# A change to a kernel

A Trainium2 kernel in Tile for eight cores. Each change is traced through the code before it is run; then its result is given, and at the end why.

## The inputs

From the reference program:

~~~python
kernel_name = 'mk_adj_resnorm_d2_adj_512_904aca'
~~~

The reference program's inputs, by name, type and shape, before any split over the cores:

~~~text
x: bfloat16 [128, 128, 512]
adj: bfloat16 [128, 128]
L0_gnn_Wq: bfloat16 [512, 512]
L0_gnn_bq: bfloat16 [512]
L0_gnn_Wk: bfloat16 [512, 512]
L0_gnn_bk: bfloat16 [512]
L0_gnn_Wv: bfloat16 [512, 512]
L0_gnn_bv: bfloat16 [512]
L0_gnn_Wo: bfloat16 [512, 512]
L0_gnn_bo: bfloat16 [512]
L1_gnn_Wq: bfloat16 [512, 512]
L1_gnn_bq: bfloat16 [512]
L1_gnn_Wk: bfloat16 [512, 512]
L1_gnn_bk: bfloat16 [512]
L1_gnn_Wv: bfloat16 [512, 512]
L1_gnn_bv: bfloat16 [512]
~~~

## The kernel

This version passes the check below.

~~~python
from contextlib import ExitStack
import concourse.bass as bass
from concourse import mybir
from concourse.libnrt import PhysicalAddress, get_dma_mask_from_physical, logical_to_physical_core_id
from concourse.masks import make_identity
AF = mybir.ActivationFunctionType
ALU = mybir.AluOpType
BF = mybir.dt.bfloat16
F32 = mybir.dt.float32
POOL = mybir.EngineType.Pool
SP = mybir.EngineType.SP
NB = 16
PHASES = [(0, 0, 2), (0, 2, 2), (1, 0, 2), (0, 4, 2), (1, 2, 2), (0, 6, 2), (1, 4, 2), (0, 8, 2), (1, 6, 2), (0, 10, 2), (1, 8, 2), (0, 12, 2), (1, 10, 2), (0, 14, 2), (1, 12, 2), (1, 14, 1), (1, 15, 1)]
COUNTS = {"pj": 2, "S": 2, "tp": 2, "U": 2, "xT": 5, "QT": 5, "KT": 5, "v": 14, "P": 4, "PM": 4, "O": 3, "OT": 2, "xc": 6, "y": 3, "st": 4}
LOOK = 1.5
GN = 256
PIECES = [(0, 2), (2, 2), (4, 2), (6, 2), (8, 2), (10, 2), (12, 2), (14, 1), (15, 1)]
NSB = 8
R_MIN, R_MAX = 1e-30, 1e30
LAT = 180
FW = 2
SELF = {"PE": 0, "ACT": 125, "DVE": 125, "POOL": 60}
def input_shard_spec():
    return {}
def rank0_of(arm):
    base = arm.logical - arm.logical % 8
    return logical_to_physical_core_id(base, arm.node_id_4)
class Op:
    __slots__ = ("eng", "durs", "dur", "fn", "deps", "acq", "rel", "prio", "start", "end", "ready", "seq")
class Planner:
    def __init__(self, pools):
        self.ops = []
        self.pools = pools
        self.slot_of = {}
        self.multi = {}
    def op(self, eng, dur, fn, deps=(), acq=(), rel=(), prio=0.0, ready=0.0):
        o = Op()
        o.durs = {eng: dur} if isinstance(eng, str) else dict(zip(eng, dur))
        o.eng = o.dur = None
        o.fn, o.deps, o.acq, o.rel, o.prio = fn, [d for d in deps if d], acq, rel, prio
        o.start = o.end = None
        o.ready = ready
        o.seq = len(self.ops)
        self.ops.append(o)
        return o
    def release_after(self, key, ops):
        self.multi[key] = list(ops)
    def plan(self):
        free = {p: [(0.0, i) for i in range(n)] for p, n in self.pools.items()}
        pool_of = {}
        eng_free = {}
        todo = {}
        for o in self.ops:
            for e in o.durs:
                todo.setdefault(e, []).append(o)
                eng_free[e] = 0.0
        for v in todo.values():
            v.sort(key=lambda o: (o.prio, o.seq))
        left = len(self.ops)
        def earliest(o, e):
            t = max(eng_free[e], o.ready)
            for d in o.deps:
                if d.end is None:
                    return None
                t = max(t, d.end + (SELF[e] if d.eng == e else LAT))
            need = {}
            for p, _ in o.acq:
                need[p] = need.get(p, 0) + 1
            for p, n in need.items():
                if len(free[p]) < n:
                    return None
                t = max(t, sorted(free[p])[n - 1][0])
            return t
        while left:
            best = None
            for e, lst in todo.items():
                cands = []
                for o in lst[:200]:
                    t = earliest(o, e)
                    if t is None:
                        continue
                    if len(o.durs) > 1:
                        other = min(max(t, eng_free[x]) + o.durs[x] for x in o.durs if x != e)
                        if other < t + o.durs[e]:
                            continue
                    cands.append((t, o))
                if not cands:
                    continue
                tmin = min(c[0] for c in cands)
                t, o = min((c for c in cands if c[0] <= tmin + 30), key=lambda c: (c[1].prio, c[1].seq))
                if best is None or t < best[0]:
                    best = (t, o, e)
            if best is None:
                raise RuntimeError("planner deadlock")
            t, o, e = best
            o.eng, o.dur = e, o.durs[e]
            o.start, o.end = t, t + o.dur
            eng_free[e] = o.end
            for p, k in o.acq:
                free[p].sort()
                _, n = free[p].pop(0)
                self.slot_of[k] = n
                pool_of[k] = p
            for k in o.rel:
                free[pool_of[k]].append((o.end + LAT, self.slot_of[k]))
            for k in [k for k, v in self.multi.items() if o in v]:
                if all(x.end is not None for x in self.multi[k]):
                    free[pool_of[k]].append((max(x.end for x in self.multi.pop(k)) + LAT, self.slot_of[k]))
            for x in o.durs:
                todo[x].remove(o)
            left -= 1
        return sorted(self.ops, key=lambda o: (o.start, o.seq))
def kernel(tc, ins, outs):
    nc = tc.nc
    out = outs[0]
    with ExitStack() as es:
        cpool = es.enter_context(tc.tile_pool(name="const", bufs=1))
        ppool = es.enter_context(tc.psum_pool(name="ps", bufs=1))
        recv = []
        for k, (i0, n) in enumerate(PIECES):
            if i0 < NB - NSB:
                recv.append(nc.dram_tensor(f"recv{k}", [7, 128, n, 512], BF)[:, :, :, :].rearrange("r p i d -> p r i d"))
            else:
                w = n * 512 + (FW if k == len(PIECES) - 1 else 0)
                recv.append(cpool.tile([128, 7, w], BF, name=f"recv{k}")[:])
        last = len(PIECES) - 1
        nc.gpsimd.memset(recv[last][:, :, 512:512 + FW], 1.0)
        cc = es.enter_context(tc.collective(replica_groups=[list(range(8))], shared_outs=recv, sems=len(PIECES)))
        def sb(name, shape, dt=BF):
            return cpool.tile(shape, dt, name=name)
        xs_all = sb("xs", [128, NB * 512 + FW])
        xs = xs_all[:, 0:NB * 512].rearrange("p (i d) -> p i d", d=512)
        okf = xs_all[:, NB * 512:NB * 512 + 1]
        last = len(PIECES) - 1
        rflag = recv[last][:, :, 512:513]
        nc.gpsimd.memset(xs_all[:, NB * 512:NB * 512 + FW], 1.0)
        x_in = ins["x"]
        pid = nc.sync.partition_id()
        W = {}
        for l in range(2):
            for n in ("Wq", "Wk", "Wv") + (("Wo",) if l == 0 else ()):
                W[l, n] = sb(f"w{l}{n}", [128, 4, 512])
        def load_w(l, n, eng):
            eng.dma_start(out=W[l, n][:], in_=ins[f"L{l}_gnn_{n}"][:, :].rearrange("(c p) n -> p c n", p=128))
        def load_x(i, n, eng):
            eng.dma_start(out=xs[:, i:i + n, :], in_=x_in[bass.ds(pid * NB + i, n)].rearrange("b p d -> p b d"))
        adj = sb("adj", [128, 128])
        bcol = sb("bcol", [128, 3, 4])
        bo_b = sb("bo_b", [128, 512])
        bv1_b = sb("bv1_b", [128, 512])
        wz = sb("wz", [128, 512])
        nc.vector.memset(wz[:], 0.0)
        def load_b(i, n):
            nc.sync.dma_start(out=bcol[:, i, :], in_=ins[n][:].rearrange("(c p) -> p c", p=128))
        for c in range(4):
            nc.scalar.dma_start(out=W[0, "Wv"][:, c, :], in_=ins["L0_gnn_Wv"][c * 128:(c + 1) * 128, :])
        load_x(0, 1, nc.sync)
        load_x(1, 1, nc.sync)
        load_x(2, 1, nc.sync)
        load_x(3, 1, nc.sync)
        load_b(0, "L0_gnn_bq")
        load_w(0, "Wq", nc.sync)
        load_w(0, "Wk", nc.scalar)
        nc.scalar.dma_start(out=adj[:], in_=ins["adj"][:, :])
        load_b(2, "L0_gnn_bv")
        load_w(0, "Wo", nc.sync)
        load_x(4, 4, nc.sync)
        nc.sync.dma_start(out=bo_b[:], in_=ins["L0_gnn_bo"][:].unsqueeze(0).broadcast_to([128, 512]))
        load_b(1, "L1_gnn_bq")
        nc.sync.dma_start(out=bv1_b[:], in_=ins["L1_gnn_bv"][:].unsqueeze(0).broadcast_to([128, 512]))
        for n in ("Wq", "Wk", "Wv"):
            load_w(1, n, nc.sync)
        load_x(8, 4, nc.sync)
        load_x(12, 4, nc.sync)
        nc.scalar.preload_act_table_set("natural_log_exp_and_others")
        ident = sb("ident", [128, 128])
        make_identity(nc, ident[:])
        bqs = sb("bqs", [128, 2, 4], F32)
        eps = sb("eps", [128, 1], F32)
        nc.gpsimd.memset(eps[:], 1e-5)
        RI = sb("RI", [128, 2 * NB, 8], F32)
        bvw = sb("bvw", [128, 4, 128])
        c0 = sb("c0", [128, 512])
        mk = [sb(f"mk{l}", [128, 128]) for l in range(2)]
        adjT = sb("adjT", [128, 128])
        SH = {
            "pj": lambda i: ppool.tile([128, 512], F32, name=f"pj{i}"),
            "S": lambda i: ppool.tile([128, 4, 128], F32, name=f"S{i}"),
            "tp": lambda i: ppool.tile([128, 4, 128], BF, name=f"tp{i}"),
            "U": lambda i: ppool.tile([128, 4, 65], F32, name=f"U{i}"),
            "xT": lambda i: sb(f"xT{i}", [128, 4, GN]),
            "QT": lambda i: sb(f"QT{i}", [128, 4, GN]),
            "KT": lambda i: sb(f"KT{i}", [128, 4, GN]),
            "v": lambda i: sb(f"v{i}", [128, 8, 65]),
            "P": lambda i: sb(f"P{i}", [128, 4, 128]),
            "PM": lambda i: sb(f"PM{i}", [128, 4, 128]),
            "O": lambda i: sb(f"O{i}", [128, 512]),
            "OT": lambda i: sb(f"OT{i}", [128, 4, 128]),
            "xc": lambda i: sb(f"xc{i}", [128, 512]),
            "y": lambda i: sb(f"y{i}", [128, 512]),
            "st": lambda i: sb(f"st{i}", [128, 12], F32),
        }
        tiles = {p: [mk_(i) for i in range(COUNTS[p])] for p, mk_ in SH.items()}
        for v in tiles["v"]:
            nc.gpsimd.memset(v[:, :, 64:65], 1.0)
        P = Planner(COUNTS)
        def T(*key):
            return tiles[key[0]][P.slot_of[key]]
        def evac(e, dst, src):
            if e == "ACT":
                nc.scalar.activation(dst, src, AF.Copy)
            else:
                nc.vector.tensor_copy(dst, src)
        def A(*key):
            return (key[0], key)
        def warm(n):
            t = T("pj", "warm")
            for _ in range(n):
                nc.tensor.matmul(t[:], lhsT=wz[:, 0:128], rhs=wz[:], start=True, stop=True)
        warm_op = P.op("PE", 2600, lambda: warm(6), acq=[A("pj", "warm")], prio=-9)
        P.op("PE", 900, lambda: warm(3), deps=[warm_op], rel=[("pj", "warm")], prio=-2.995)
        T_LOAD = {0: 2800, 1: 4500, 2: 4900, 3: 5300}
        for i in range(4, 16):
            T_LOAD[i] = 13000 if i < 8 else (20500 if i < 12 else 22000)
        T_W = {(0, "Wv"): 3700, (0, "Wq"): 7200, (0, "Wk"): 8800, (0, "Wo"): 11000, (1, "Wq"): 16000, (1, "Wk"): 17500, (1, "Wv"): 19000}
        def prep_dve():
            nc.vector.tensor_scalar_mul(bqs[:, 0, :], bcol[:, 0, :], 0.125)
        def prep_dve1():
            nc.vector.tensor_scalar_mul(bqs[:, 1, :], bcol[:, 1, :], 0.125)
        o_bqs = P.op("DVE", 100, prep_dve, prio=-2.5, ready=6000)
        P.op("DVE", 100, prep_dve1, prio=1, ready=16000)
        def prep_adj():
            t = T("tp", "adj")
            nc.tensor.transpose(t[:, 0, :], adj[:], ident[:])
        o_adjT = P.op("PE", 100, prep_adj, acq=[A("tp", "adj")], prio=-3, ready=9500)
        def prep_mask():
            t = T("tp", "adj")
            nc.vector.tensor_scalar(mk[0][:], t[:, 0, :], 1.0, None, ALU.is_equal)
            nc.vector.tensor_scalar(mk[1][:], t[:, 0, :], 0.0, None, ALU.not_equal)
        o_mask = P.op("DVE", 300, prep_mask, deps=[o_adjT], rel=[("tp", "adj")], prio=-5)
        def prep_bvw():
            nc.vector.tensor_copy(bvw[:], bcol[:, 2, :].unsqueeze(2).broadcast_to([128, 4, 128]))
        o_bvw = P.op("DVE", 400, prep_bvw, prio=0.1, ready=10000)
        def c0_pe():
            p = T("pj", "c0")
            for c in range(4):
                nc.tensor.matmul(p[:], lhsT=bvw[:, c, :], rhs=W[0, "Wo"][:, c, :], start=c == 0, stop=c == 3)
        o_c0p = P.op("PE", 1052, c0_pe, deps=[o_bvw], acq=[A("pj", "c0")], prio=0.2, ready=T_W[0, "Wo"])
        def c0_dve():
            nc.vector.tensor_tensor(c0[:], T("pj", "c0")[:], bo_b[:], ALU.add)
        o_c0 = P.op("DVE", 602, c0_dve, deps=[o_c0p], rel=[("pj", "c0")], prio=-5)
        x_ready = {}
        def plan_proj(ph, l, i0, n, base):
            N = n * 128
            xk, qk, kk = ("xT", ph), ("QT", ph), ("KT", ph)
            units = [("x", b) for b in range(n)]
            vs = [("v", b) for b in range(n)]
            if base is None:
                units += vs
            m = 4 // n
            for dc in range(0, 4, m):
                units += [("q", tuple(range(dc, dc + m))), ("k", tuple(range(dc, dc + m)))]
            if base is not None:
                units += vs
            ev = {}
            pes = []
            res = {"q": [], "k": [], "v": []}
            nu = len(units)
            for ui, (kind, a) in enumerate(units):
                pr = base + n * ui / nu if base is not None else -3 + 0.01 * ui
                if kind == "x":
                    tk = ("tp", "x", ph, a)
                    def f(a=a, tk=tk):
                        t = T(*tk)
                        for c in range(4):
                            nc.tensor.transpose(t[:, c, :], xs[:, i0 + a, c * 128:(c + 1) * 128], ident[:])
                    def g(eng, a=a, tk=tk):
                        evac(eng, T(*xk)[:, :, a * 128:(a + 1) * 128], T(*tk)[:])
                    o = P.op("PE", 270, f, deps=[x_ready.get(i0 + a)] if l == 1 else [warm_op], acq=[A(*tk)], prio=pr, ready=T_LOAD[i0 + a] if l == 0 else 0)
                    e = P.op(("DVE", "ACT"), (335, 480), g, deps=[o], acq=[A(*xk)] if a == 0 else [], rel=[tk], prio=pr - 1)
                    if a > 0:
                        e.deps.append(ev["x", 0])
                    ev["x", a] = e
                elif kind in "qk":
                    pk = ("pj", kind, ph, a)
                    w = W[l, "W" + kind]
                    def f(a=a, pk=pk, w=w):
                        p = T(*pk)
                        for dc in a:
                            d0 = (dc - a[0]) * N
                            for c in range(4):
                                nc.tensor.matmul(p[:, d0:d0 + N], lhsT=w[:, c, dc * 128:(dc + 1) * 128], rhs=T(*xk)[:, c, 0:N], start=c == 0, stop=c == 3)
                    o = P.op("PE", len(a) * 4 * N * 0.514, f, deps=[ev["x", b] for b in range(n)], acq=[A(*pk)], prio=pr, ready=T_W[l, "W" + kind])
                    pes.append(o)
                    key = qk if kind == "q" else kk
                    na = len(a)
                    def view(dst, na=na):
                        return dst.rearrange("p (a t) -> p a t", a=na)
                    engs, durs = ("ACT", "DVE"), (55 + na * N * 0.833, 70 + na * N * 1.04)
                    if kind == "q" and na == 1:
                        engs, durs = ("ACT", "DVE"), (145 + N * 0.833, 130 + N * 1.04)
                        def g(eng, a=a, pk=pk):
                            if eng == "ACT":
                                nc.scalar.activation(T(*qk)[:, a[0], 0:N], T(*pk)[:, 0:N], AF.Identity, bias=bqs[:, l, a[0]:a[0] + 1], scale=0.125)
                            else:
                                nc.vector.tensor_scalar(T(*qk)[:, a[0], 0:N], T(*pk)[:, 0:N], 0.125, bqs[:, l, a[0]:a[0] + 1], ALU.mult, ALU.add)
                    elif kind == "q":
                        engs, durs = ("DVE",), (70 + na * N * 1.04,)
                        def g(a=a, pk=pk, view=view):
                            nc.vector.scalar_tensor_tensor(T(*qk)[:, a[0]:a[-1] + 1, 0:N], view(T(*pk)[:]), 0.125, bqs[:, l, a[0]:a[-1] + 1].unsqueeze(2).broadcast_to([128, len(a), N]), ALU.mult, ALU.add)
                    else:
                        def g(eng, a=a, pk=pk, view=view):
                            evac(eng, T(*kk)[:, a[0]:a[-1] + 1, 0:N], view(T(*pk)[:, 0:len(a) * N]))
                    deps = [o] + ([o_bqs] if kind == "q" else [])
                    if res[kind]:
                        deps.append(res[kind][0])
                    e = P.op(engs, durs, g, deps=deps, acq=[A(*key)] if not res[kind] else [], rel=[pk], prio=pr - 1)
                    res[kind].append(e)
                else:
                    pk = ("pj", "v", ph, a)
                    vk = ("v", ph, a)
                    def f(a=a, pk=pk):
                        p = T(*pk)
                        for c in range(4):
                            nc.tensor.matmul(p[:], lhsT=T(*xk)[:, c, a * 128:(a + 1) * 128], rhs=W[l, "Wv"][:, c, :], start=c == 0, stop=c == 3)
                    def g(eng, a=a, pk=pk, vk=vk):
                        evac(eng, T(*vk)[:, :, 0:64], T(*pk)[:].rearrange("p (h d) -> p h d", h=8))
                    o = P.op("PE", 1052, f, deps=[ev["x", a]], acq=[A(*pk)], prio=pr, ready=T_W[l, "Wv"])
                    pes.append(o)
                    e = P.op(("ACT", "DVE"), (480, 605), g, deps=[o], acq=[A(*vk)], rel=[pk], prio=pr - 1)
                    res["v"].append(e)
            P.release_after(xk, pes)
            return res
        done_upto = [0]
        row_done = {}
        def plan_item(ph, l, i0, n, b, idx, pres):
            i = i0 + b
            it = (ph, b)
            last = b == n - 1
            ts = slice(b * 128, (b + 1) * 128)
            qk, kk, vk = ("QT", ph), ("KT", ph), ("v", ph, b)
            sk = [("S", it, t) for t in range(2)]
            def s_pe():
                for dc in range(4):
                    for t in range(2):
                        r = slice(t * 64, t * 64 + 64)
                        nc.tensor.matmul(T(*sk[t])[:, dc, :], lhsT=T(*kk)[r, dc, ts], rhs=T(*qk)[r, dc, ts], start=True, stop=True)
            o_s = P.op("PE", 375, s_pe, deps=pres["q"] + pres["k"], acq=[A(*k) for k in sk], rel=[qk, kk] if last else [], prio=idx)
            xck = ("xc", it)
            add = c0 if l == 0 else bv1_b
            def xc_pool():
                nc.gpsimd.tensor_tensor(T(*xck)[:], xs[:, i, :], add[:], ALU.add)
            o_xc = P.op("POOL", 1110, xc_pool, deps=[o_c0] if l == 0 else [x_ready[i]], acq=[A(*xck)], prio=idx, ready=T_LOAD[i])
            ok = ("O", it)
            norms = []
            for t in range(2):
                pk, mkk, uk = ("P", it, t), ("PM", it, t), ("U", it, t)
                def ex(t=t, pk=pk):
                    nc.scalar.activation(T(*pk)[:], T(*sk[t])[:], AF.Exp)
                o_e = P.op("ACT", 490, ex, deps=[o_s], acq=[A(*pk)], rel=[sk[t]], prio=idx)
                def mm(t=t, pk=pk, mkk=mkk):
                    nc.vector.tensor_tensor(T(*mkk)[:], T(*pk)[:], mk[l][:].unsqueeze(1).broadcast_to([128, 4, 128]), ALU.mult)
                o_m = P.op("DVE", 340, mm, deps=[o_e, o_mask], acq=[A(*mkk)], rel=[pk], prio=idx)
                def av(t=t, mkk=mkk, uk=uk):
                    U = T(*uk)
                    for j in range(4):
                        nc.tensor.matmul(U[:, j, :], lhsT=T(*mkk)[:, j, :], rhs=T(*vk)[:, 2 * j + t, :], start=True, stop=True)
                o_av = P.op("PE", 133, av, deps=[o_m, pres["v"][b]], acq=[A(*uk)], rel=[mkk] + ([vk] if t == 1 else []), prio=idx - 2)
                def rec(t=t, uk=uk):
                    nc.vector.reciprocal(RI[:, l * NB + i, t * 4:t * 4 + 4], T(*uk)[:, :, 64])
                o_rec = P.op("DVE", 90, rec, deps=[o_av], prio=idx - 1)
                rec_ops.setdefault((l, i), []).append(o_rec)
                def nrm(t=t, uk=uk):
                    U = T(*uk)
                    ri = RI[:, l * NB + i, t * 4:t * 4 + 4]
                    Ov = T(*ok)[:].rearrange("p (j t d) -> p t j d", t=2, d=64)
                    nc.vector.tensor_tensor(Ov[:, t], U[:, :, 0:64], ri.unsqueeze(2).broadcast_to([128, 4, 64]), ALU.mult)
                norms.append(P.op("DVE", 335, nrm, deps=[o_rec] + ([] if t == 0 else [norms[0]]), acq=[A(*ok)] if t == 0 else [], rel=[uk], prio=idx - 1))
            yk, stk = ("y", it), ("st", it)
            if l == 0:
                tk, otk, wk = ("tp", "o", it), ("OT", it), ("pj", "o", it)
                def ot():
                    t = T(*tk)
                    for c in range(4):
                        nc.tensor.transpose(t[:, c, :], T(*ok)[:, c * 128:(c + 1) * 128], ident[:])
                o_ot = P.op("PE", 270, ot, deps=norms, acq=[A(*tk)], rel=[ok], prio=idx - 2)
                def ote(eng):
                    evac(eng, T(*otk)[:], T(*tk)[:])
                o_ote = P.op(("DVE", "ACT"), (335, 480), ote, deps=[o_ot], acq=[A(*otk)], rel=[tk], prio=idx - 1)
                def wo():
                    p = T(*wk)
                    for c in range(4):
                        nc.tensor.matmul(p[:], lhsT=T(*otk)[:, c, :], rhs=W[0, "Wo"][:, c, :], start=c == 0, stop=c == 3)
                o_wo = P.op("PE", 1052, wo, deps=[o_ote], acq=[A(*wk)], rel=[otk], prio=idx - 2, ready=T_W[0, "Wo"])
                def yy():
                    nc.vector.tensor_tensor(T(*yk)[:], T(*wk)[:], T(*xck)[:], ALU.add)
                o_y = P.op("DVE", 602, yy, deps=[o_wo, o_xc], acq=[A(*yk)], rel=[wk, xck], prio=idx - 1)
            else:
                def yy():
                    nc.vector.tensor_tensor(T(*yk)[:], T(*ok)[:], T(*xck)[:], ALU.add)
                o_y = P.op("DVE", 340, yy, deps=norms + [o_xc], acq=[A(*yk)], rel=[ok, xck], prio=idx - 1)
            def bn():
                nc.vector.bn_stats(T(*stk)[:, 0:6], T(*yk)[:])
            o_bn = P.op("DVE", 602, bn, deps=[o_y], acq=[A(*stk)], prio=idx - 1)
            def bna():
                nc.vector.bn_aggr(T(*stk)[:, 6:8], T(*stk)[:, 0:6])
            o_bn = P.op("DVE", 75, bna, deps=[o_bn], prio=idx - 1)
            def rstd():
                st = T(*stk)
                nc.scalar.activation(st[:, 8:9], st[:, 7:8], AF.Ln, bias=eps[:])
                nc.scalar.activation(st[:, 9:10], st[:, 8:9], AF.Exp, scale=-0.5)
            o_r = P.op("ACT", 520, rstd, deps=[o_bn], prio=idx - 2)
            def ln():
                st = T(*stk)
                nc.vector.tensor_scalar(xs[:, i, :], T(*yk)[:], st[:, 6:7], st[:, 9:10], ALU.subtract, ALU.mult)
            o_ln = P.op("DVE", 330, ln, deps=[o_r], rel=[yk, stk], prio=idx - 1)
            if l == 0:
                x_ready[i] = o_ln
            else:
                row_done[i] = o_ln
        def store_own(i0, n):
            nc.sync.dma_start(out=out[i0:i0 + n].rearrange("b p d -> p b d"), in_=xs[:, i0:i0 + n, :])
        def rank0_take(k, incs):
            i0, n = PIECES[k]
            cc.wait_inc(cc.sems[k], incs, acquire=[recv[k]])
            for j in range(n):
                src = recv[k][:, :, j, :] if i0 < NB - NSB else recv[k][:, :, j * 512:(j + 1) * 512]
                nc.sync.dma_start(out=out.rearrange("(r i) p d -> i p r d", r=8)[i0 + j][:, 1:8, :], in_=src)
        def exchange(k):
            i0, n = PIECES[k]
            store_own(i0, n)
            for arm in tc.SwitchCoreId([POOL, SP]):
                rank = arm.logical % 8
                d = rank0_of(arm)
                dpa = PhysicalAddress.from_phys(d, node_id=arm.node_id_4)
                if rank == 0:
                    base = arm.logical - arm.logical % 8
                    incs = sum(bin(get_dma_mask_from_physical(logical_to_physical_core_id(base + r, arm.node_id_4), d)).count("1") for r in range(1, 8))
                    if k == 0:
                        cc.wait_entry_barrier(synchronizes=recv)
                    rank0_take(k, incs)
                else:
                    src = xs[:, i0:i0 + n, :] if i0 < NB - NSB else xs_all[:, i0 * 512:(i0 + n) * 512 + (FW if k == last else 0)]
                    cc.remote_dma(
                        recv[k][:, rank - 1], src,
                        remote_sem=cc.sems[k], pid=dpa.pnc, routing_id=dpa.rid,
                        dma_engine_mask=get_dma_mask_from_physical(arm.pa.phys, d))
        scr = [sb(f"scr{j}", [128, 2 * NB, 8], F32) for j in range(2)]
        okc = sb("okc", [128, 4], F32)
        rec_ops = {}
        def check(dst, l, i0, n):
            v = RI[:, l * NB + i0:l * NB + i0 + n, :]
            a_, b_ = scr[0][:, 0:n, :], scr[1][:, 0:n, :]
            nc.vector.tensor_scalar(a_, v, R_MIN, None, ALU.is_ge)
            nc.vector.scalar_tensor_tensor(b_, v, R_MAX, a_, ALU.is_le, ALU.mult)
            nc.vector.tensor_reduce(dst, b_, mybir.AxisListType.XY, ALU.min)
        def check_adj():
            a_, b_ = scr[0][:, 0:16, :], scr[1][:, 0:16, :]
            v = adj[:].rearrange("p (a b) -> p a b", b=8)
            nc.vector.tensor_scalar(a_, v, 0.0, None, ALU.is_equal)
            nc.vector.scalar_tensor_tensor(b_, v, 1.0, a_, ALU.is_equal, ALU.add)
            nc.vector.tensor_reduce(okc[:, 3:4], b_, mybir.AxisListType.XY, ALU.min)
        def check_last():
            check(okc[:, 2:3], 1, NB - 1, 1)
            nc.vector.tensor_reduce(okf, okc[:], mybir.AxisListType.X, ALU.min)
        idx = 0
        starts = []
        for (l, i0, n) in PHASES:
            starts.append(idx)
            idx += n
        pk = 0
        pend = plan_proj(0, *PHASES[0], None)
        for ph, (l, i0, n) in enumerate(PHASES):
            for b in range(n):
                plan_item(ph, l, i0, n, b, starts[ph] + b, pend)
                if l == 1 and i0 + b == NB - 1:
                    allrec = [o for (ll, ii), v in rec_ops.items() if (ll, ii) != (1, NB - 1) for o in v]
                    o1 = P.op("DVE", 700, lambda: check(okc[:, 0:1], 0, 0, NB), deps=[o for (ll, ii), v in rec_ops.items() if ll == 0 for o in v], prio=starts[ph] - 3)
                    o2 = P.op("DVE", 700, lambda: check(okc[:, 1:2], 1, 0, NB - 1), deps=allrec, prio=starts[ph] - 3)
                    o3 = P.op("DVE", 500, check_adj, prio=6, ready=12000)
                    o_okf = P.op("DVE", 400, check_last, deps=rec_ops[1, NB - 1] + [o1, o2, o3], prio=starts[ph] - 0.5)
                if l == 1:
                    while pk < len(PIECES) and PIECES[pk][0] + PIECES[pk][1] <= i0 + b + 1:
                        j0, m = PIECES[pk]
                        P.op("POOL", 800, lambda k=pk: exchange(k), deps=[row_done[j] for j in range(j0, j0 + m)] + ([o_okf] if pk == last else []), prio=starts[ph] + b)
                        pk += 1
            if ph + 1 < len(PHASES):
                l2, j0, n2 = PHASES[ph + 1]
                pend = plan_proj(ph + 1, l2, j0, n2, starts[ph] + LOOK)
        order = P.plan()
        f = 0
        for i0_, n_ in PIECES:
            f = max(f, max(row_done[j].end for j in range(i0_, i0_ + n_)) + 900 + 600 * n_ + 5100) + (2550 if i0_ >= NB - NSB else 3500) * n_
        print("COMM", round(f + 1500))
        print("ROWS", [round(row_done[i].end / 1000, 1) for i in range(NB)])
        for e in ("PE", "ACT", "DVE", "POOL"):
            v = [o for o in order if o.eng == e]
            print("PLAN", e, "busy", round(sum(o.dur for o in v)), "end", round(max(o.end for o in v)))
        E = mybir.EngineType
        with tc.manual_schedule(engines={E.PE, E.Activation, E.DVE, E.Pool}):
            for o in order:
                if len(o.durs) > 1:
                    o.fn(o.eng)
                else:
                    o.fn()
        onesf = sb("onesf", [128, 1])
        nc.vector.memset(onesf[:], 1.0)
        fps = tiles["U"][0]
        nc.tensor.matmul(fps[0:1, 0, 0:7], lhsT=onesf[:], rhs=recv[last][:, :, 512], start=True, stop=True)
        nc.tensor.matmul(fps[0:1, 0, 7:8], lhsT=onesf[:], rhs=okf, start=True, stop=True)
        fmin = sb("fmin", [1, 2], F32)
        nc.vector.tensor_reduce(fmin[:, 0:1], fps[0:1, 0, 0:8], mybir.AxisListType.X, ALU.min)
        fint = sb("fint", [1, 1], mybir.dt.int32)
        nc.vector.tensor_scalar(fint[:], fmin[:, 0:1], 127.5, None, ALU.is_lt)
        bad = nc.values_load(fint[0:1, 0:1], min_val=0, max_val=1)
        with tc.If(bad > 0):
            fallback(tc, nc, ins, out, sb, tiles, W, ident, adj, bqs, c0, bv1_b, eps)
def fallback(tc, nc, ins, out, sb, tiles, W, ident, adj, bqs, c0, bv1_b, eps):
    masks = [sb(f"fm{l}", [128, 128]) for l in range(2)]
    nc.vector.tensor_scalar(masks[0][:], adj[:], -1.0, 1e9, ALU.add, ALU.mult)
    nc.vector.tensor_scalar(masks[1][:], adj[:], 0.0, -1e9, ALU.is_equal, ALU.mult)
    xb = sb("f_xb", [128, 512])
    xT, QT, KT = (tiles[k][0][:, :, 0:128] for k in ("xT", "QT", "KT"))
    v = tiles["v"][0]
    PT = sb("f_PT", [128, 8, 128])
    Pm = sb("f_P", [128, 2, 4, 128])
    Sm = sb("f_Sm", [128, 4, 128], F32)
    nm = sb("f_nm", [128, 2, 4], F32)
    O, xc, y, OT, st = (tiles[k][0] for k in ("O", "xc", "y", "OT", "st"))
    pj, tp = tiles["pj"][0], tiles["tp"][0]
    ri = sb("f_ri", [128, 2, 4], F32)
    def transpose4(dst, src):
        for c in range(4):
            nc.tensor.transpose(tp[:, c, :], src(c), ident[:])
        nc.vector.tensor_copy(dst, tp[:])
    with tc.For_i(0, 8 * NB) as ib:
        nc.sync.dma_start(out=xb[:], in_=ins["x"][bass.ds(ib, 1)].rearrange("b p d -> p (b d)"))
        for l in range(2):
            transpose4(xT, lambda c: xb[:, c * 128:(c + 1) * 128])
            for wn, dst in (("Wq", QT), ("Wk", KT)):
                for dc in range(4):
                    for c in range(4):
                        nc.tensor.matmul(pj[:, dc * 128:(dc + 1) * 128], lhsT=W[l, wn][:, c, dc * 128:(dc + 1) * 128], rhs=xT[:, c, :], start=c == 0, stop=c == 3)
                for dc in range(4):
                    if wn == "Wq":
                        nc.scalar.activation(dst[:, dc, :], pj[:, dc * 128:(dc + 1) * 128], AF.Identity, bias=bqs[:, l, dc:dc + 1], scale=0.125)
                    else:
                        nc.scalar.activation(dst[:, dc, :], pj[:, dc * 128:(dc + 1) * 128], AF.Copy)
            for c in range(4):
                nc.tensor.matmul(pj[:], lhsT=xT[:, c, :], rhs=W[l, "Wv"][:, c, :], start=c == 0, stop=c == 3)
            nc.scalar.activation(v[:, :, 0:64], pj[:].rearrange("p (h d) -> p h d", h=8), AF.Copy)
            for t in range(2):
                S = tiles["S"][t]
                for dc in range(4):
                    r = slice(t * 64, t * 64 + 64)
                    nc.tensor.matmul(S[:, dc, :], lhsT=QT[r, dc, :], rhs=KT[r, dc, :], start=True, stop=True)
                for j in range(4):
                    nc.vector.tensor_tensor_reduce(out=Sm[:, j, :], in0=S[:, j, :], in1=masks[l][:], scale=-1.0, scalar=3.0e38, op0=ALU.add, op1=ALU.min, accum_out=nm[:, t, j:j + 1])
                    nc.scalar.activation(Pm[:, t, j, :], Sm[:, j, :], AF.Exp, bias=nm[:, t, j:j + 1], scale=-1.0)
                transpose4(PT[:, t * 4:t * 4 + 4, :], lambda c, t=t: Pm[:, t, c, :])
                U = tiles["U"][t]
                for j in range(4):
                    nc.tensor.matmul(U[:, j, :], lhsT=PT[:, t * 4 + j, :], rhs=v[:, 2 * j + t, :], start=True, stop=True)
                nc.vector.reciprocal(ri[:, t, :], U[:, :, 64])
                Ov = O[:].rearrange("p (j t d) -> p t j d", t=2, d=64)
                nc.vector.tensor_tensor(Ov[:, t], U[:, :, 0:64], ri[:, t, :].unsqueeze(2).broadcast_to([128, 4, 64]), ALU.mult)
            nc.vector.tensor_tensor(xc[:], xb[:], (c0 if l == 0 else bv1_b)[:], ALU.add)
            if l == 0:
                transpose4(OT[:], lambda c: O[:, c * 128:(c + 1) * 128])
                for c in range(4):
                    nc.tensor.matmul(pj[:], lhsT=OT[:, c, :], rhs=W[0, "Wo"][:, c, :], start=c == 0, stop=c == 3)
                nc.vector.tensor_tensor(y[:], pj[:], xc[:], ALU.add)
            else:
                nc.vector.tensor_tensor(y[:], O[:], xc[:], ALU.add)
            nc.vector.bn_stats(st[:, 0:6], y[:])
            nc.vector.bn_aggr(st[:, 6:8], st[:, 0:6])
            nc.scalar.activation(st[:, 8:9], st[:, 7:8], AF.Ln, bias=eps[:])
            nc.scalar.activation(st[:, 9:10], st[:, 8:9], AF.Exp, scale=-0.5)
            nc.vector.tensor_scalar(xb[:], y[:], st[:, 6:7], st[:, 9:10], ALU.subtract, ALU.mult)
        nc.sync.dma_start(out=out[bass.ds(ib, 1)].rearrange("b p d -> p (b d)"), in_=xb[:])
~~~

## The check

Each version is built for the chip and then run in the instruction-level simulator with its race detector on. The run must end, and the outputs must be finite and agree with the reference within bounds. A version can fail by a data race, a semaphore race, a deadlock, NaN or inf, wrong values, a read of memory that it has not written, or a refusal by the build. The simulator fills memory that was never written with NaN and refuses most reads of bytes that still belong to an earlier tile. Tile gives a tile its slot at its first write; tiles of one tag take their slots in the order in which the code first writes them, while other ready work may be reordered; a deadlock over slots is found when the kernel is built.

## Change 1, to the kernel above

~~~diff
--- before.py
+++ after.py
@@ -11,10 +11,11 @@
 SP = mybir.EngineType.SP
 NB = 16
 PHASES = [(0, 0, 2), (0, 2, 2), (1, 0, 2), (0, 4, 2), (1, 2, 2), (0, 6, 2), (1, 4, 2), (0, 8, 2), (1, 6, 2), (0, 10, 2), (1, 8, 2), (0, 12, 2), (1, 10, 2), (0, 14, 2), (1, 12, 2), (1, 14, 1), (1, 15, 1)]
-COUNTS = {"pj": 2, "S": 2, "tp": 2, "U": 2, "xT": 5, "QT": 5, "KT": 5, "v": 14, "P": 4, "PM": 4, "O": 3, "OT": 2, "xc": 6, "y": 3, "st": 4}
+COUNTS = {"pj": 2, "S": 2, "tp": 2, "U": 2, "xT": 3, "QT": 5, "KT": 5, "v": 12, "P": 4, "PM": 4, "O": 3, "OT": 2, "xc": 6, "y": 3, "st": 4}
 LOOK = 1.5
 GN = 256
-PIECES = [(0, 2), (2, 2), (4, 2), (6, 2), (8, 2), (10, 2), (12, 2), (14, 1), (15, 1)]
+PIECES = [(0, 2), (2, 2), (4, 2), (6, 2), (8, 2), (10, 2), (12, 1), (13, 1), (14, 1), (15, 1)]
+T_OPEN = 36000
 NSB = 8
 R_MIN, R_MAX = 1e-30, 1e30
 LAT = 180
@@ -125,7 +126,8 @@
                 recv.append(cpool.tile([128, 7, w], BF, name=f"recv{k}")[:])
         last = len(PIECES) - 1
         nc.gpsimd.memset(recv[last][:, :, 512:512 + FW], 1.0)
-        cc = es.enter_context(tc.collective(replica_groups=[list(range(8))], shared_outs=recv, sems=len(PIECES)))
+        open_cc = lambda: es.enter_context(tc.collective(replica_groups=[list(range(8))], shared_outs=recv, sems=len(PIECES)))
+        cc_box = []
         def sb(name, shape, dt=BF):
             return cpool.tile(shape, dt, name=name)
         xs_all = sb("xs", [128, NB * 512 + FW])
@@ -152,24 +154,28 @@
         nc.vector.memset(wz[:], 0.0)
         def load_b(i, n):
             nc.sync.dma_start(out=bcol[:, i, :], in_=ins[n][:].rearrange("(c p) -> p c", p=128))
+        xT0 = sb("xTin", [128, 4, NB * 128])
+        def load_xT(i, n):
+            nc.sync.dma_start_transpose(xT0[:, :, i * 128:(i + n) * 128], x_in[bass.ds(pid * NB + i, n)].rearrange("b p d -> (b p) d"))
         for c in range(4):
             nc.scalar.dma_start(out=W[0, "Wv"][:, c, :], in_=ins["L0_gnn_Wv"][c * 128:(c + 1) * 128, :])
-        load_x(0, 1, nc.sync)
-        load_x(1, 1, nc.sync)
-        load_x(2, 1, nc.sync)
-        load_x(3, 1, nc.sync)
-        load_b(0, "L0_gnn_bq")
-        load_w(0, "Wq", nc.sync)
-        load_w(0, "Wk", nc.scalar)
-        nc.scalar.dma_start(out=adj[:], in_=ins["adj"][:, :])
-        load_b(2, "L0_gnn_bv")
+        load_xT(0, 2)
+        load_w(0, "Wq", nc.scalar)
+        load_w(0, "Wk", nc.sync)
+        for i, n in enumerate(["L0_gnn_bq", "L1_gnn_bq", "L0_gnn_bv"]):
+            nc.gpsimd.dma_start(out=bcol[:, i, :], in_=ins[n][:].rearrange("(c p) -> p c", p=128))
+        nc.gpsimd.dma_start(out=adj[:], in_=ins["adj"][:, :])
+        load_xT(2, 2)
+        nc.gpsimd.dma_start(out=bo_b[:], in_=ins["L0_gnn_bo"][:].unsqueeze(0).broadcast_to([128, 512]))
         load_w(0, "Wo", nc.sync)
+        load_x(0, 4, nc.sync)
+        load_xT(4, 4)
         load_x(4, 4, nc.sync)
-        nc.sync.dma_start(out=bo_b[:], in_=ins["L0_gnn_bo"][:].unsqueeze(0).broadcast_to([128, 512]))
-        load_b(1, "L1_gnn_bq")
-        nc.sync.dma_start(out=bv1_b[:], in_=ins["L1_gnn_bv"][:].unsqueeze(0).broadcast_to([128, 512]))
+        nc.gpsimd.dma_start(out=bv1_b[:], in_=ins["L1_gnn_bv"][:].unsqueeze(0).broadcast_to([128, 512]))
         for n in ("Wq", "Wk", "Wv"):
             load_w(1, n, nc.sync)
+        load_xT(8, 4)
+        load_xT(12, 4)
         load_x(8, 4, nc.sync)
         load_x(12, 4, nc.sync)
         nc.scalar.preload_act_table_set("natural_log_exp_and_others")
@@ -217,12 +223,10 @@
             t = T("pj", "warm")
             for _ in range(n):
                 nc.tensor.matmul(t[:], lhsT=wz[:, 0:128], rhs=wz[:], start=True, stop=True)
-        warm_op = P.op("PE", 2600, lambda: warm(6), acq=[A("pj", "warm")], prio=-9)
-        P.op("PE", 900, lambda: warm(3), deps=[warm_op], rel=[("pj", "warm")], prio=-2.995)
-        T_LOAD = {0: 2800, 1: 4500, 2: 4900, 3: 5300}
-        for i in range(4, 16):
-            T_LOAD[i] = 13000 if i < 8 else (20500 if i < 12 else 22000)
-        T_W = {(0, "Wv"): 3700, (0, "Wq"): 7200, (0, "Wk"): 8800, (0, "Wo"): 11000, (1, "Wq"): 16000, (1, "Wk"): 17500, (1, "Wv"): 19000}
+        warm_op = P.op("PE", 3400, lambda: warm(8), acq=[A("pj", "warm")], rel=[("pj", "warm")], prio=-9)
+        T_XT = [3500] * 2 + [9500] * 2 + [13500] * 4 + [22000] * 4 + [24000] * 4
+        T_LOAD = [12500] * 4 + [16000] * 4 + [26000] * 4 + [28000] * 4
+        T_W = {(0, "Wv"): 3500, (0, "Wq"): 5500, (0, "Wk"): 7000, (0, "Wo"): 11000, (1, "Wq"): 17500, (1, "Wk"): 19000, (1, "Wv"): 20500}
         def prep_dve():
             nc.vector.tensor_scalar_mul(bqs[:, 0, :], bcol[:, 0, :], 0.125)
         def prep_dve1():
@@ -253,7 +257,9 @@
         def plan_proj(ph, l, i0, n, base):
             N = n * 128
             xk, qk, kk = ("xT", ph), ("QT", ph), ("KT", ph)
-            units = [("x", b) for b in range(n)]
+            units = [("x", b) for b in range(n)] if l else []
+            def XT():
+                return T(*xk) if l else xT0[:, :, i0 * 128:(i0 + n) * 128]
             vs = [("v", b) for b in range(n)]
             if base is None:
                 units += vs
@@ -276,7 +282,7 @@
                             nc.tensor.transpose(t[:, c, :], xs[:, i0 + a, c * 128:(c + 1) * 128], ident[:])
                     def g(eng, a=a, tk=tk):
                         evac(eng, T(*xk)[:, :, a * 128:(a + 1) * 128], T(*tk)[:])
-                    o = P.op("PE", 270, f, deps=[x_ready.get(i0 + a)] if l == 1 else [warm_op], acq=[A(*tk)], prio=pr, ready=T_LOAD[i0 + a] if l == 0 else 0)
+                    o = P.op("PE", 270, f, deps=[x_ready[i0 + a]], acq=[A(*tk)], prio=pr)
                     e = P.op(("DVE", "ACT"), (335, 480), g, deps=[o], acq=[A(*xk)] if a == 0 else [], rel=[tk], prio=pr - 1)
                     if a > 0:
                         e.deps.append(ev["x", 0])
@@ -289,8 +295,8 @@
                         for dc in a:
                             d0 = (dc - a[0]) * N
                             for c in range(4):
-                                nc.tensor.matmul(p[:, d0:d0 + N], lhsT=w[:, c, dc * 128:(dc + 1) * 128], rhs=T(*xk)[:, c, 0:N], start=c == 0, stop=c == 3)
-                    o = P.op("PE", len(a) * 4 * N * 0.514, f, deps=[ev["x", b] for b in range(n)], acq=[A(*pk)], prio=pr, ready=T_W[l, "W" + kind])
+                                nc.tensor.matmul(p[:, d0:d0 + N], lhsT=w[:, c, dc * 128:(dc + 1) * 128], rhs=XT()[:, c, 0:N], start=c == 0, stop=c == 3)
+                    o = P.op("PE", len(a) * 4 * N * 0.514, f, deps=[ev.get(("x", b)) for b in range(n)], acq=[A(*pk)], prio=pr, ready=max(T_W[l, "W" + kind], T_XT[i0 + n - 1] if l == 0 else 0))
                     pes.append(o)
                     key = qk if kind == "q" else kk
                     na = len(a)
@@ -322,14 +328,15 @@
                     def f(a=a, pk=pk):
                         p = T(*pk)
                         for c in range(4):
-                            nc.tensor.matmul(p[:], lhsT=T(*xk)[:, c, a * 128:(a + 1) * 128], rhs=W[l, "Wv"][:, c, :], start=c == 0, stop=c == 3)
+                            nc.tensor.matmul(p[:], lhsT=XT()[:, c, a * 128:(a + 1) * 128], rhs=W[l, "Wv"][:, c, :], start=c == 0, stop=c == 3)
                     def g(eng, a=a, pk=pk, vk=vk):
                         evac(eng, T(*vk)[:, :, 0:64], T(*pk)[:].rearrange("p (h d) -> p h d", h=8))
-                    o = P.op("PE", 1052, f, deps=[ev["x", a]], acq=[A(*pk)], prio=pr, ready=T_W[l, "Wv"])
+                    o = P.op("PE", 1052, f, deps=[ev.get(("x", a))], acq=[A(*pk)], prio=pr, ready=max(T_W[l, "Wv"], T_XT[i0 + n - 1] if l == 0 else 0))
                     pes.append(o)
                     e = P.op(("ACT", "DVE"), (480, 605), g, deps=[o], acq=[A(*vk)], rel=[pk], prio=pr - 1)
                     res["v"].append(e)
-            P.release_after(xk, pes)
+            if l:
+                P.release_after(xk, pes)
             return res
         done_upto = [0]
         row_done = {}
@@ -421,12 +428,14 @@
         def store_own(i0, n):
             nc.sync.dma_start(out=out[i0:i0 + n].rearrange("b p d -> p b d"), in_=xs[:, i0:i0 + n, :])
         def rank0_take(k, incs):
+            cc = cc_box[0]
             i0, n = PIECES[k]
             cc.wait_inc(cc.sems[k], incs, acquire=[recv[k]])
             for j in range(n):
                 src = recv[k][:, :, j, :] if i0 < NB - NSB else recv[k][:, :, j * 512:(j + 1) * 512]
                 nc.sync.dma_start(out=out.rearrange("(r i) p d -> i p r d", r=8)[i0 + j][:, 1:8, :], in_=src)
         def exchange(k):
+            cc = cc_box[0]
             i0, n = PIECES[k]
             store_own(i0, n)
             for arm in tc.SwitchCoreId([POOL, SP]):
@@ -487,6 +496,7 @@
             if ph + 1 < len(PHASES):
                 l2, j0, n2 = PHASES[ph + 1]
                 pend = plan_proj(ph + 1, l2, j0, n2, starts[ph] + LOOK)
+        P.op("POOL", 200, lambda: cc_box.append(open_cc()), prio=-9, ready=T_OPEN)
         order = P.plan()
         f = 0
         for i0_, n_ in PIECES:
@@ -497,12 +507,14 @@
             v = [o for o in order if o.eng == e]
             print("PLAN", e, "busy", round(sum(o.dur for o in v)), "end", round(max(o.end for o in v)))
         E = mybir.EngineType
-        with tc.manual_schedule(engines={E.PE, E.Activation, E.DVE, E.Pool}):
-            for o in order:
-                if len(o.durs) > 1:
-                    o.fn(o.eng)
-                else:
-                    o.fn()
+        region = tc.manual_schedule(engines={E.PE, E.Activation, E.DVE, E.Pool})
+        region.__enter__()
+        for o in order:
+            if len(o.durs) > 1:
+                o.fn(o.eng)
+            else:
+                o.fn()
+        region.__exit__(None, None, None)
         onesf = sb("onesf", [128, 1])
         nc.vector.memset(onesf[:], 1.0)
         fps = tiles["U"][0]
@@ -514,16 +526,14 @@
         nc.vector.tensor_scalar(fint[:], fmin[:, 0:1], 127.5, None, ALU.is_lt)
         bad = nc.values_load(fint[0:1, 0:1], min_val=0, max_val=1)
         with tc.If(bad > 0):
-            fallback(tc, nc, ins, out, sb, tiles, W, ident, adj, bqs, c0, bv1_b, eps)
-def fallback(tc, nc, ins, out, sb, tiles, W, ident, adj, bqs, c0, bv1_b, eps):
-    masks = [sb(f"fm{l}", [128, 128]) for l in range(2)]
+            fallback(tc, nc, ins, out, sb, tiles, W, ident, adj, bqs, c0, bv1_b, eps, mk)
+def fallback(tc, nc, ins, out, sb, tiles, W, ident, adj, bqs, c0, bv1_b, eps, mk):
+    masks = mk
     nc.vector.tensor_scalar(masks[0][:], adj[:], -1.0, 1e9, ALU.add, ALU.mult)
     nc.vector.tensor_scalar(masks[1][:], adj[:], 0.0, -1e9, ALU.is_equal, ALU.mult)
-    xb = sb("f_xb", [128, 512])
+    xb = tiles["y"][1]
     xT, QT, KT = (tiles[k][0][:, :, 0:128] for k in ("xT", "QT", "KT"))
     v = tiles["v"][0]
-    PT = sb("f_PT", [128, 8, 128])
-    Pm = sb("f_P", [128, 2, 4, 128])
     Sm = sb("f_Sm", [128, 4, 128], F32)
     nm = sb("f_nm", [128, 2, 4], F32)
     O, xc, y, OT, st = (tiles[k][0] for k in ("O", "xc", "y", "OT", "st"))
@@ -556,11 +566,11 @@
                     nc.tensor.matmul(S[:, dc, :], lhsT=QT[r, dc, :], rhs=KT[r, dc, :], start=True, stop=True)
                 for j in range(4):
                     nc.vector.tensor_tensor_reduce(out=Sm[:, j, :], in0=S[:, j, :], in1=masks[l][:], scale=-1.0, scalar=3.0e38, op0=ALU.add, op1=ALU.min, accum_out=nm[:, t, j:j + 1])
-                    nc.scalar.activation(Pm[:, t, j, :], Sm[:, j, :], AF.Exp, bias=nm[:, t, j:j + 1], scale=-1.0)
-                transpose4(PT[:, t * 4:t * 4 + 4, :], lambda c, t=t: Pm[:, t, c, :])
+                    nc.scalar.activation(tiles["P"][t][:, j, :], Sm[:, j, :], AF.Exp, bias=nm[:, t, j:j + 1], scale=-1.0)
+                transpose4(tiles["PM"][t][:], lambda c, t=t: tiles["P"][t][:, c, :])
                 U = tiles["U"][t]
                 for j in range(4):
-                    nc.tensor.matmul(U[:, j, :], lhsT=PT[:, t * 4 + j, :], rhs=v[:, 2 * j + t, :], start=True, stop=True)
+                    nc.tensor.matmul(U[:, j, :], lhsT=tiles["PM"][t][:, j, :], rhs=v[:, 2 * j + t, :], start=True, stop=True)
                 nc.vector.reciprocal(ri[:, t, :], U[:, :, 64])
                 Ov = O[:].rearrange("p (j t d) -> p t j d", t=2, d=64)
                 nc.vector.tensor_tensor(Ov[:, t], U[:, :, 0:64], ri[:, t, :].unsqueeze(2).broadcast_to([128, 4, 64]), ALU.mult)
~~~

### Trace

1. Hunks, in order.
 - `COUNTS`: xT 5→3, v 14→12. `PIECES` has ten entries, row 12/13 split. `T_OPEN = 36000` is new.
 - The collective becomes the lambda `open_cc`, stored in `cc_box`.
 - New SBUF tile `xT0` [128, 4, 2048] bf16, filled by `nc.sync.dma_start_transpose`. Loads are reordered over sync, scalar and gpsimd.
 - Warm-up is one op of 8 matmuls. `T_XT`, `T_LOAD` and `T_W` get new numbers.
 - `plan_proj`: layer 0 has no "x" units and reads `XT()`, so it takes no xT slot.
 - `rank0_take` and `exchange` read `cc_box[0]`. A POOL op opens the collective.
 - The region is entered and left by explicit calls.
 - `fallback` reuses `mk`, `y[1]`, `P[t]` and `PM[t]`.

2. Space. Old and new recv pieces in SBUF come to the same amount: three rows moved from (12,2),(14,1) to (12,1),(13,1),(14,1), all 7168 bytes a row, and the last is 7196. Added: xT0, 4·2048·2 = 16384 bytes a partition. Removed: two xT (4096), two v (2080 before padding), and in the fallback `fm` 512, `f_xb` 1024, `f_PT` 2048, `f_P` 2048. Net growth is about 4.6 KB. The tiles add up to roughly 193 KB, against about 208 KiB usable by the Trainium skill's SBUF page, that is 212,992 bytes. There is room.

3. Contents of xT0. Four chunks c, partition p, column token. `load_xT(0, 2)` has input [(b p), d] = [256, 512] and output [128, 4, 256]. The old evacuation gave xT[p, c, tok] = x[tok, c·128+p]. Does the transposing DMA split d as c·128+p? The builder's rule for a three-dimensional output is not printed; c-outer is the natural reading of [512, 256] laid over 128 partitions. Legality: SBUF destination, 2-byte dtype (the unchanged `load_x` already copies x to bf16 xs on the sync queue, which cannot cast), 256 a multiple of 16, offsets of i·256 bytes are 32-byte aligned. Coverage: (0,2), (2,2), (4,4), (8,4), (12,4) fills columns 0 to 2047. Each column has one writer before its read.

4. Two transposing streams corrupt each other, and a transpose beside remote writes can hang, by the DMA page of the Trainium skill. All five transposes are on `nc.sync`, so there is one stream. `pid` belongs to sync, and every load with `pid` stays there. Could a remote write arrive while a core still transposes? The opening is now a POOL op with `ready=T_OPEN`, while the transposes are issued before the region. Planned time alone orders nothing on the machine. However, a sender's first piece needs rows 0 and 1 of layer 1, and Tile serializes transposes against remote-DMA sends on the same core. For the receiver, the entry handshake inside `tc.collective` is not printed, so that side stays a residual risk rather than a finding.

5. `cc_box[0]` before the append? `P.op("POOL", 200, lambda: cc_box.append(open_cc()), prio=-9, ready=T_OPEN)` has no deps, and `exchange` has no dep on it. The printed plan sorts by start. An exchange starting before 36000 would raise an IndexError at build. Estimate row 1 of layer 1: the first v projection at 3500, q at 5600, k at 7000, second pair until about 10150; `o_s` near 10900. Row 0 of layer 0 goes through exp, mask, AV, OT, Wo and norm to about 19000. Layer 1 phase 2 adds transposes, four projections of 1053 and one more chain, so 31000 is the shortest path.

6. Step 5 leaves out contention on DVE. Per layer-0 item DVE carries 2·340 + 2·90 + 2·335 + 335 + 602 + 602 + 75 + 330 plus 602 for q, about 4.1 µs; layer 1 is about 3.8 µs. Six items (indices 0 to 5) are near 24 µs of DVE from about 10 µs, if other work does not fit in between. Row 1 then ends near 34 to 38 µs, plus LAT 180. The constant 36000 lies in that range. When both are ready, `prio=-9` wins over `starts[ph] + b`; if the exchange's start is at or after 36000, the opening comes first. The hand sum cannot settle the last microsecond. Later exchanges are certainly after it.

7. Slots in the plan. Layer 0 projections now depend only on load times, so they can run ahead. QT and KT have 5; `o_s` releases both without waiting for xc, needing only S. For layer 0, xT is never acquired, and `if l: P.release_after(xk, pes)` matches that; an unguarded call would meet an unknown key in `pool_of`. `ev.get(("x", b))` yields None, filtered by `[d for d in deps if d]`. With xT at 3, only layer-1 phases hold it, freed after their projections. v: 12 slots cover six two-row phases, freed at t == 1 of each item. No cycle appears.

8. Biases: enumerate gives 0→L0_bq, 1→L1_bq, 2→L0_bv, and `bqs` reads 0 and 1 while `bvw` reads 2. These match the old mapping. Without the second warm op, `rel=[("pj","warm")]` sits on the one remaining op, so the slot returns.

9. Pieces. Row 12 closes at `PIECES[pk][0] + PIECES[pk][1] <= 13` and row 13 at 14. Semaphores: `sems=len(PIECES)` = 10, indices 0 to 9. The width for k = 7 is 512, and `recv[k][:, :, 0:512]` fits. `last` is 9 with width 514; the flag memset precedes the opening in code on gpsimd, and the opening runs on POOL too.

10. Context handling. `open_cc` enters on `es` inside the region, while `region.__exit__` runs before `es` unwinds. The collective therefore still spans the tail and the If, as before. Whether the builder accepts an opening inside a manual region is not shown; nothing printed forbids it.

11. Fallback. `masks = mk` overwrites mk after all main mask reads; Tile orders that WAR. xb = `y[1]`, y = `y[0]`: distinct. `P[t]` is written per j, transposed into `PM[t]`, then read as `lhsT=tiles["PM"][t][:, j, :]`: shape [128,128], same meaning as PT. O, OT and st use index 0 of other tags, with no overlap.

12. Weighing. Only the planned order of opening against exchange(0) and the layout of the transposing DMA remain open. The riskiest new access is the layer-0 matmul on `xT0[:, :, i0 * 128:(i0 + n) * 128]`; `load_xT` writes those same columns, and Tile tracks the dependence. The numbers put the first exchange close to 36000 with no certain breach, so a pass is forecast with moderate confidence. The alternative is a build error.

Verdict before the run: it passes the check (chance of passing: 64 in 100).

### Result

The version passed the check.

## Why change 1 passed

A near version deadlocked:

~~~text
concourse.bass_interp.DeadlockException: Deadlock detected!
Tile xT0_173 (needed by I-483, InstTensorCopy from kernel.py::219) is waiting for a slot of tag 'xT0' (without tag= or offset=, a tile's tag is its name) of pool 'const' (bufs=1); all of that tag's slots are held by xT0_124.
If the tiles on a line above must be live at the same time, raise bufs= for their tag or give some of them another tag.
Core 0, ins I-486, InstTensorTensor from kernel.py::384 deadlocked waiting for instruction I-483, InstTensorCopy from kernel.py::219 to start in instruction I-486
[cut]
~~~

From that version to this one:

~~~diff
--- before.py
+++ after.py
@@ -155,5 +155,5 @@
         def load_b(i, n):
             nc.sync.dma_start(out=bcol[:, i, :], in_=ins[n][:].rearrange("(c p) -> p c", p=128))
-        xT0 = sb("xT0", [128, 4, NB * 128])
+        xT0 = sb("xTin", [128, 4, NB * 128])
         def load_xT(i, n):
             nc.sync.dma_start_transpose(xT0[:, :, i * 128:(i + n) * 128], x_in[bass.ds(pid * NB + i, n)].rearrange("b p d -> (b p) d"))
~~~

The place where the near version broke is the name of the new input buffer. `"xT": lambda i: sb(f"xT{i}", [128, 4, GN])` already makes a tile called `xT0`, and `sb` passes the name to pool `const`, opened with `bufs=1`. The rule comes from the message: without `tag=` or `offset=`, a tile's tag is its name, and tiles of one tag share that tag's slots of the pool. `xT0 = sb("xTin", [128, 4, NB * 128])` gives the buffer its own tag; the Python variable's name plays no part.

The near version wrote `sb("xT0", ...)`. Its message has `xT0_173`, needed by the tensor copy I-483, waiting for the one `xT0` slot held by `xT0_124`. The holder is likely the DMA-filled input and the waiter likely the layer-1 tile `tiles["xT"][0]`; the message prints no shapes. Layer 0 reads its input up to phase `(0, 14, 2)`, while layer 1 first evacuates into its own xT in phase `(1, 0, 2)`. Under the fixed manual order, later layer-0 work likely sits behind the blocked copy, so the holder's last read never comes. The message shows I-486 stuck behind I-483.

Before the change, only the `xT{i}` tile with i = 0 used that tag. Tile finds such a deadlock while building, so the near version was not run on a chip. The pass says nothing about silicon.

The trace in hindsight. The forecast was right. It did not rest on the deciding point: no step compared the new tile's name with `f"xT{i}"`. Step 7's "No cycle appears" came from the planner's slot counts, which do not see Tile's tags.

Step 12 is false: "Only the planned order of opening against exchange(0) and the layout of the transposing DMA remain open". Steps 4 and 10 also left open the receiver's handshake and an opening inside the manual region, and tag sharing was never tested.

Steps 5 and 6 estimate the plan's times; steps 3, 4 and 10 rest on builder behaviour not printed. The pass settles, for this build and simulator run, that the opening precedes the first exchange, that the opening is accepted, and that the transposed layout agrees with the reference. The remote-write hazard on a chip stays open, not run.

To carry over. When a change adds a tile through a helper that uses its name as its tag in a one-buffer pool, expand every formatted name in that pool and check that none equals the new one. A planner that models only its own slots will not show the clash.
